# A change to a kernel

A Trainium2 kernel in raw Bass. Each change is traced through the code before it is run; then its result is given, and at the end why.

## The inputs

From the reference program:

~~~python
kernel_name = 'mk_gnn_resnorm_d2_gnn_r8_43d098'
~~~

The reference program's inputs, by name, type and shape:

~~~text
x: float32 [6250, 128]
src: int32 [100000]
dst: int32 [100000]
edge_attr_64: float32 [100000, 64]
edge_weight: float32 [100000]
L0_gnn_Wm: float32 [257, 128]
L0_gnn_bm: float32 [128]
L0_gnn_W1: float32 [256, 128]
L0_gnn_b1: float32 [128]
L0_gnn_W2: float32 [128, 128]
L0_gnn_b2: float32 [128]
L1_gnn_node_att_W: float32 [3, 128, 128]
L1_gnn_rel_att_W: float32 [3, 128, 128]
L1_gnn_rel_att_W1: float32 [3, 64, 128]
L1_gnn_rel_att_b1: float32 [3, 128]
L1_gnn_rel_att_W2: float32 [3, 128]
L1_gnn_rel_att_b2: float32 [3]
L1_gnn_node_fc_W: float32 [128, 128]
L1_gnn_node_fc_b: float32 [128]
L1_gnn_edge_fc_W: float32 [64, 64]
L1_gnn_edge_fc_b: float32 [64]
L1_gnn_out_fc_W: float32 [256, 128]
L1_gnn_out_fc_b: float32 [128]
L1_gnn_gate_W: float32 [128, 1]
L1_gnn_gate_b: float32 [1]
~~~

## The kernel

This version passes the check below. Parts that the changes do not touch are left out, as marked.

~~~python
from contextlib import ExitStack
import concourse.bass as bass
from concourse import mybir
F32 = mybir.dt.float32
I32 = mybir.dt.int32
BF16 = mybir.dt.bfloat16
F32R = mybir.dt.float32r
ALU = mybir.AluOpType
ACT = mybir.ActivationFunctionType
X = mybir.AxisListType.X
P = 128
N, E, D, DE, M = 6250, 100000, 128, 64, 3
# ... lines 13 to 17 left out
GJ = 4
NG = 8
IJ = GJ * NG
TAIL = 4
NBLK = -(-N // P)
CB = 7
CN = CB * P
NCH = NBLK // CB
NP = NBLK * P
ACCW = NP + W
# ... lines 28 to 39 left out
assert MAXIT * IJ + TAIL * GJ <= JP and NBLK == CB * NCH and NT < PAD_DST
GATE_BANKS = (7, 0, 1, 2, 3, 4)
class Count:
    def __init__(self, eng, sem, base=0):
        self.eng, self.sem, self.base, self.n = eng, sem, base, 0
# ... lines 45 to 48 left out
    def wait(self, n=None):
        self.eng.wait_ge(self.sem, self.base + (self.n if n is None else n))
    def link(self, ins):
        self.add(ins)
        self.wait()
# ... lines 54 to 69 left out
def tensors(nc, ctx):
# ... lines 71 to 74 left out
    t["ident"], t["shift"] = t["shift_ident"][:, 1:1 + P], t["shift_ident"][:, 0:P]
# ... lines 76 to 81 left out
    t["iota_c"] = sb("iota_c", [P, NBLK])
    t["end_idx"] = sb("end_idx", [P, NBLK], I32)
    t["tile_of_job"] = sb("tile_of_job", [P, JC], I32)
    t["hT"] = sb("hT", [P, ACCW])
    t["has_n"] = sb("has_n", [P, NBLK])
    t["gate_n"] = sb("gate_n", [P, NBLK])
    t["acc"] = sb("acc", [P, 5, ACCW])
# ... lines 89 to 91 left out
    t["banks"] = ctx.enter_context(nc.psum_tensor("banks", [P, 8, 512], F32))
# ... lines 93 to 105 left out
class RunsInput:
    def __init__(self, nc, ctx, new_sems, t):
        (self.edges_loaded, self.weights_loaded, self.x_loaded, self.out_weights_loaded, self.tables_stored) = new_sems.kept(
            "b_edges_loaded", "b_weights_loaded", "b_x_loaded", "b_out_weights_loaded", "b_tables_stored")
        self.gathered = new_sems.kept(*[f"b_gathered{s}" for s in range(RG)])
        self.ca = ca = region(nc, ctx, "b_region", 8190)
        self.cb = cb = Carve(t["acc"][:, 2:5, :].rearrange("p a b -> p (a b)"))
        self.H = cb(HB * ST16 * P).rearrange("p (k f) -> p k f", f=P)
        self.rows = cb(RG * G4).rearrange("p (s j f) -> p s j f", s=RG, j=GJ)
        self.idx, self.wgt, self.rst = ca(EP, I32), ca(EP), ca(EP)
# ... lines 116 to 125 left out
    def load_edges(self, sp, i):
        by_part = lambda ap, off: ap[off:off + EC].rearrange("(p k) -> p k", p=P)
        for to, src in ((self.idx, by_part(i["src"], 0)), (self.rst.bitcast(I32), by_part(i["dst"], 1)),
                        (self.sideI[:, 0:2], by_part(i["dst"], 0)[:, 0:2]),
                        (self.sideI[:, 2:4], by_part(i["dst"], 1 + EP)[:, 0:2]), (self.wgt, by_part(i["w"], 0))):
            sp.dma_start(to, src).then_inc(self.edges_loaded, 16)
    def load_feature_weights(self, sp, i):
        for to, src in ((self.wwb, i["ww"].partition_broadcast(P)), (self.weT[:, 0:DE], i["weT"]),
# ... lines 134 to 136 left out
            sp.dma_start(to, src).then_inc(self.weights_loaded, 16)
    def load_out_weights(self, sp, i):
        for to, src in ((self.att.rearrange("p (m f) -> p m f", m=M), i["attT"].rearrange("m j d -> j m d")),
                        (self.rel.rearrange("p (m f) -> p m f", m=M), i["relT"].rearrange("m j d -> j m d")),
                        (self.o1, i["outW"][0:D, :]), (self.o2, i["outW"][D:2 * D, :])):
            sp.dma_start(to, src).then_inc(self.out_weights_loaded, 16)
    def load_node_weights(self, sp, i):
        for to, src in ((self.wd, i["Wm"][0:D, :]), (self.w1a, i["W1"][0:D, :]), (self.w1b, i["W1"][D:2 * D, :]),
                        (self.w2n, i["W2"]), (self.bm, i["bm"]), (self.b2r, i["b2v"].partition_broadcast(P))):
            sp.dma_start(to, src).then_inc(self.x_loaded, 16)
    def gather(self, pool, d, g, j):
        s, k = g % RG, g * GJ + j
        pool.indirect_dma_start(self.rows[:, s, j, :], None, d["B"],
                                bass.IndirectOffsetOnAxis(self.idx[:, k:k + 1], 0)).then_inc(self.gathered[s], 16)
def phase_tables(nc, new_sems, t, i, d, runs):
    with ExitStack() as ctx:
        (ld, ldw, cst, ch, stt, peS, peR, peT, cpT, pb, bcp) = new_sems("a_loaded", "a_ws_loaded", "a_consts", "a_chain", "a_tiles_stored",
# ... lines 154 to 158 left out
        accf = t["acc"][:, :, :].rearrange("p a b -> p (a b)")
        ca = cb = Carve(accf)
# ... lines 161 to 182 left out
        bank = t["psum"]
        ident, ones = t["ident"], ca(P)
        block = ctx.enter_context(nc.Block())
        @block.gpsimd
        def _(pool):
# ... lines 188 to 192 left out
            c.add(nc.gpsimd.affine_select(out=ident[:, :], in_=ident[:, :], compare_op=ALU.not_equal, fill=1.0,
# ... lines 194 to 202 left out
            c.add(nc.gpsimd.iota(t["iota_c"][:, :], [[P, NBLK]], base=0, channel_multiplier=1,
# ... lines 204 to 207 left out
            pool.wait_ge(ch, CH_TJ)
# ... lines 209 to 218 left out
        def _(sp):
# ... lines 220 to 233 left out
            sp.wait_ge(ch, CH_REC)
# ... lines 235 to 242 left out
            sp.wait_ge(ch, CH_BASE)
# ... lines 244 to 249 left out
        def _(dve):
            c = Count(dve, ch)
# ... lines 252 to 301 left out
            for n, dst in enumerate((t["src_col"], t["rel_col"])):
                for half in range(2):
                    dve.wait_ge(peT, 2 + 2 * n + half)
                    nc.vector.tensor_copy(dst[:, half * 512:half * 512 + 512],
                                          bank[2 + half][:, :]).then_inc(cpT, 1)
        @block.tensor
        def _(pe):
# ... lines 309 to 319 left out
            pe.wait_ge(ch, CH_KM)
# ... lines 321 to 323 left out
            pe.wait_ge(ch, CH_KM + 2)
            for k in range(TC):
                last = nc.tensor.matmul(bank[2 + k // 4][:, k % 4 * P:k % 4 * P + P],
                                        rec[:, k, START:START + 1].to_broadcast([P, P]), ident[:, :],
# ... lines 328 to 331 left out
            pe.wait_ge(ch, CH_TJ + 3)
            nc.tensor.matmul(bank[0][0:JC, 0:P], base, ident[:, :], start=True, stop=True).then_inc(peT, 1)
            pe.wait_ge(ch, CH_BASE)
            for n, field in enumerate((job[:, :, SRC:SRC + P], rel)):
                for half in range(2):
                    if n:
                        pe.wait_ge(cpT, 2 * n - 1 + half)
                    for k in range(4):
                        last = nc.tensor.matmul(bank[2 + half][:, k * P:(k + 1) * P], field[:, half * 4 + k, :],
                                                ident[:, :], start=True, stop=True)
                    last.then_inc(peT, 1)
        @block.scalar
        def _(act):
            for c in range(NCH):
                act.wait_ge(pb, c + 1)
                if c >= 2:
                    act.wait_ge(bst[c % 2], 16 * (c // 2))
                k = 4 + c % 2 * 2
                nc.scalar.activation(bo[c % 2][:, 0:4 * P], bank[k][:, :], ACT.Copy)
                nc.scalar.activation(bo[c % 2][:, 4 * P:CN], bank[k + 1][:, 0:CN - 4 * P], ACT.Copy).then_inc(bcp, 1)
CH_KM = 12
CH_REC = CH_KM + 3 + 1
CH_TJ = CH_REC + 3 + 2 + JC + 1
CH_BASE = CH_TJ + 8 + 1
def group_bases(nc, ring, eng_type, q, count=GJ):
    at = q % NG * GJ
    _, v = nc.values_load_multi_w_load_instructions(
        ring[0:1, at:at + count], engines=[eng_type], min_val=0, max_val=N,
        skip_runtime_bounds_check_because="the table's entries are held to at most N when it is made")
    return v
def iterations(eng, t):
# ... lines 363 to 373 stand in the diff
    pool.wait_ge(idx_ready, NG)
    for q in range(NG):
        gathers(q)
        if q == 0:
            after_first()
    with pool.Fori(0, rest) as it:
        for q in range(NG):
# ... lines 381 to 398 stand in the diff
UC = NE // 2
assert PG == 2 * UNITS and NE == 2 * UC
MARK_AT, SEL_AT, COUNT_AT, STEP = 2, 0, 7, 2
SHIFT_AT, HAS_AT = 100, 105
PART_PE, PART_DVE, PART_STEP = 104, 108, 5
NC4 = -(-NBLK // 4)
def widths(c):
    z = min(4, NBLK - 4 * c)
    return z, z * P
def phase_runs(nc, new_sems, t, i, d, runs):
    with ExitStack() as ctx:
        (pre, pre2, ch, ex, flg, hse, tm, ra, dt, gc, ohd, sel, cnt, has, fxi, fxd, enT, enc, enb,
         hr, hrc, gd, h1, h1c, h2, h2d, xbd, owp, owc, ows) = new_sems(*["b_" + n for n in (
                "fold_product", "fold_copied", "chain", "extra_chain", "flag_rows",
                "setup_done", "mlp_product", "relu_done", "dots_done", "gates_copied", "owner_marked",
                "owner_rows", "owner_counted", "counts_shifted", "fix_index", "fix_done",
                "end_turned", "end_scanned", "end_turned_back", "has_rows", "has_copied", "part_done", "hidden",
                "hidden_copied", "hidden_out", "hidden_out_taken", "x_biased", "out_product", "out_copied",
                "out_stored")])
        fg, fsc = new_sems.kept("b_fix_gathered", "b_fix_stored")
        ld, wld, xl, owl, gat = (runs.edges_loaded, runs.weights_loaded, runs.x_loaded, runs.out_weights_loaded, runs.gathered)
        hst = new_sems(*[f"b_runs_stored{s}" for s in range(HB)])
        eld = new_sems("b_even_features_loaded", "b_odd_features_loaded")
        gst = new_sems(*[f"b_gates_stored{s}" for s in range(2)])
        ca, cb, rows, H = runs.ca, runs.cb, runs.rows, runs.H
        other = Carve(t["gate_col"][:, :, :].rearrange("p a b -> p (a b)"))
        rt = [[c(2 * G4) for _ in range(M)] for c in (cb, other)]
        wgt, rst, dF = runs.wgt, runs.rst, ca(EP + 1)
        dI = rst.bitcast(I32)
# ... lines 428 to 433 left out
        mine = ca(NBLK), ca(NBLK)
        later = ca(P)
        oh = [ca(P) for _ in range(2)]
        scr = ca(EP)
        cp = ca(2 * NBLK).rearrange("p (a b) -> p a b", a=2)
        cross, pen, single, fix = ca(1), ca(1), ca(1), ca(1)
        fixI = ca(1, I32)
        penrow, crossrow = ca(P), ca(P)
        total, prev = ca(NBLK), ca(NBLK)
        ctot, inn, fixrows, fixed = ca(P), ca(P), ca(P), ca(P)
        wd, w1a, w1b, w2n, bm, hb1, b2r = runs.wd, runs.w1a, runs.w1b, runs.w2n, runs.bm, runs.hb1, runs.b2r
        nhb1 = ca(1)
        hrep, G = cb(G4), cb(G4)
        att, rel, o1, o2, wout = runs.att, runs.rel, runs.o1, runs.o2, runs.wout
        xT = t["hT"]
        negH1 = t["acc"][:, 0, :]
        xb = t["acc"][:, 1, 0:NP].rearrange("p (b f) -> p b f", f=P)
        bank, banks = t["psum"], t["banks"]
        ident = t["ident"]
        two = lambda k, a, z: banks[:, k:k + 2, a:z]
        halves = lambda ap: ap.rearrange("p (h e) -> p h e", h=2)
        block = ctx.enter_context(nc.Block())
        LASTR = 2 * EP
        def all_stored(s):
            n = len(range(s, EP // ST16, HB))
            return 16 * (n + LASTST - 1 if (EP // ST16 - 1) % HB == s else n)
        def r_done(k):
            return 2 * k + 3 if k < EP - 1 else LASTR
        @block.gpsimd
        def _(pool):
# ... lines 464 to 472 stand in the diff
            for s in range(HB):
                pool.wait_ge(hst[s], all_stored(s))
            pool.indirect_dma_start(fixrows, None, d["runs"],
                                    bass.IndirectOffsetOnAxis(fixI[:, 0:1], 0)).then_inc(fg, 16)
            pool.wait_ge(fxd, 1)
            pool.indirect_dma_start(d["runs"], bass.IndirectOffsetOnAxis(fixI[:, 0:1], 0), fixed, None
                                    ).then_inc(fsc, 16)
            pool.wait_ge(fsc, 16)
        @block.sync
        def _(sp):
            sp.wait_ge(owc, 1)
            sp.dma_start(d["wout"], wout).then_inc(ows, 16)
            for b in range(EP // ST16):
                s = b % HB
                steps = ST16 if b < EP // ST16 - 1 else ST16 // LASTST
                for a in range(0, ST16, steps):
                    sp.wait_ge(ch, r_done(ST16 * b + a + steps - 1))
                    sp.dma_start(d["runs"][0:EC, :].rearrange("(p k) f -> p k f", p=P)
                                 [:, ST16 * b + a:ST16 * b + a + steps, :],
                                 H[:, s * ST16 + a:s * ST16 + a + steps, :]).then_inc(hst[s], 16)
                if b == 1:
                    sp.wait_ge(runs.tables_stored, (1 + 1 + 1 + GJ + 1) * 16)
                    sp.dma_start(xb.rearrange("p b f -> p (b f)"), i["xrow"]).then_inc(xl, 16)
            for s in range(HB):
                sp.wait_ge(hst[s], all_stored(s))
            sp.wait_ge(xl, 7 * 16)
        @block.tensor
        def _(pe):
# ... lines 501 to 506 left out
            nc.tensor.matmul(bank[2][:, 0:P], cross.to_broadcast([P, P]), ident[:, :], start=True, stop=True)
            nc.tensor.matmul(bank[2][:, P:2 * P], pen.to_broadcast([P, P]), ident[:, :], start=True, stop=True
# ... lines 509 to 518 left out
            def mlp(u):
                pe.wait_ge(eld[u // UC % 2], 16 * (u // UC // 2 + 1))
                for m in range(M):
# ... lines 522 to 528 left out
                    last.then_inc(tm, 1)
# ... lines 530 to 552 left out
            def shifted_counts():
                pe.wait_ge(cnt, NBLK)
                view = bank[0][:, 0:2 * NBLK].rearrange("p (a b) -> p a b", a=2)
                nc.tensor.matmul(view, t["shift"], cp, start=True, stop=True)
                nc.tensor.matmul(bank[0][0:1, 2 * NBLK:4 * NBLK], ident[:, P - 1:P], cp, start=True, stop=True
                                 ).then_inc(has, 1)
            def node_part(c):
# ... lines 560 to 566 left out
                for k in range(z):
                    nc.tensor.matmul(bank[0][:, k * P:(k + 1) * P],
                                     t["has_n"][:, 4 * c + k:4 * c + k + 1].to_broadcast([P, P]), ident[:, :],
# ... lines 570 to 579 left out
            for g in range(PG):
# ... lines 581 to 585 left out
                if 0 <= b < NBLK and off == 0:
# ... lines 587 to 596 left out
            pe.wait_ge(ch, LASTR)
            nc.tensor.transpose(bank[0][:, 0:P], H[:, (EP - 1) % (HB * ST16), :], ident[:, :]).then_inc(enT, 1)
            pe.wait_ge(enc, 1)
            nc.tensor.transpose(bank[1][:, 0:P], inn, ident[:, :]).then_inc(enb, 1)
        @block.scalar
        def _(act):
# ... lines 603 to 609 left out
            def relus(u):
                for m in range(M):
                    n = M * u + m
                    act.wait_ge(tm, n + 1)
# ... lines 614 to 617 left out
            def store(u):
                act.wait_ge(gc, u + 1)
                to = d["gates"][2 * u * GJ:2 * (u + 1) * GJ, :].rearrange("(h t) (m e) -> h m t e", h=2, m=M)
                for h in range(2):
                    act.dma_start(to[h], gout[u % 2][h * W:h * W + M, :].rearrange("m (t e) -> m t e", t=GJ)
                                  ).then_inc(gst[u % 2], 16)
            act.wait_ge(owp, 1)
            nc.scalar.activation(wout, bank[3][:, :], ACT.Copy, scale=1.0 / 3.0).then_inc(owc, 1)
            relus(0)
            act.wait_ge(ows, 16)
            for g in range(PG):
# ... lines 629 to 648 left out
                if 0 <= c < NC4 and off == 2:
                    z, n = widths(c)
                    act.wait_ge(h1, c + 1)
                    nc.scalar.activation(negH1[:, c * G4:c * G4 + n], bank[2][:, 0:n], ACT.Identity, bias=nhb1, scale=-1.0
# ... lines 653 to 657 left out
        def _(dve):
# ... lines 659 to 691 left out
            def extra(g):
                b, off = divmod(g - MARK_AT, STEP)
                if 0 <= b < NBLK and off == 0:
                    mark_owner(b)
                b, off = divmod(g - COUNT_AT, STEP)
                if 0 <= b < NBLK and off == 0:
# ... lines 698 to 707 left out
            def step(k):
                s, j = k // GJ % RG, k % GJ
                if j == 0:
                    dve.wait_ge(gat[s], 64 * (k // (GJ * RG) + 1))
                nc.vector.scalar_tensor_tensor(rows[:, s, j, :], wwb, wgt[:, k:k + 1], rows[:, s, j, :],
                                               ALU.mult, ALU.add).then_inc(ch, 1)
            def run(k):
# ... lines 715 to 718 left out
                dve.wait_ge(ch, 2 * k + 1)
                n = HB * ST16
                nc.vector.scalar_tensor_tensor(H[:, k % n, :], H[:, (k - 1) % n, :], rst[:, k:k + 1], rows[:, s, j, :],
                                               ALU.add, ALU.max).then_inc(ch, 1)
# ... lines 723 to 734 left out
            def has_edges():
                dve.wait_ge(cnt, NBLK)
                dve.wait_ge(has, 1)
                c.link(nc.vector.scalar_tensor_tensor(total, cp[:, 0, :], float(EP), cp[:, 1, :], ALU.mult, ALU.add))
                turned = bank[0][:, 0:4 * NBLK].rearrange("p (n a b) -> p n a b", n=2, a=2)
                c.link(nc.vector.tensor_copy(cp, turned[:, 0, :, :]))
                c.link(nc.vector.tensor_tensor(cp[0:1, :, 1:NBLK], cp[0:1, :, 1:NBLK], turned[0:1, 1, :, 0:NBLK - 1],
# ... lines 742 to 780 left out
def hold(eng):
    eng.nop(nofuse=True)
def blocks_view(bank, a, z):
    return bank[:, 0:(z - a) * P].rearrange("p (b f) -> p b f", f=P)
def phase_nodes0(nc, new_sems, t, i, d):
    with ExitStack() as ctx:
        (wld, ert, erc, p1, mx, p2, va, ask, root, sh, ln, xt, xtc, hp, hpc, st, ch) = new_sems(*["n_" + n for n in (
                "weights_loaded", "rows_turned", "rows_copied", "hidden_product", "hidden_bounded", "out_product",
# ... lines 789 to 793 left out
        gat = new_sems.kept(*[f"n_rows_gathered{c}" for c in range(NC4)])
        ca = region(nc, ctx, "n_region", 8190)
        cb = Carve(t["acc"][:, 2:5, :].rearrange("p a b -> p (a b)"))
# ... lines 797 to 801 left out
        ends = cb(NBLK * P).rearrange("p (b f) -> p b f", f=P)
# ... lines 803 to 808 left out
        negH1 = t["acc"][:, 0, :]
        xb = t["acc"][:, 1, 0:NP].rearrange("p (b f) -> p b f", f=P)
        x1T = t["hT"]
        bank, banks = t["psum"], t["banks"]
        OUT = [bank[3], bank[7]]
        H = banks[:, 5:7, 0:2 * (P + 1)].rearrange("p a (b f) -> p a b f", f=P + 1)
        ident = t["ident"]
# ... lines 816 to 818 left out
        def _(sp):
# ... lines 820 to 826 left out
            def store_x1(c):
                z, n = widths(c)
                sp.wait_ge(ln, c + 1)
# ... lines 830 to 839 left out
        def _(pool):
            for b in range(NBLK):
                if b % 4 == 0 and b // 4 >= 3:
                    pool.wait_ge(ert, b // 4 - 2)
                pool.indirect_dma_start(ends[:, b, :], None, d["runs"],
                                        bass.IndirectOffsetOnAxis(t["end_idx"][:, b:b + 1], 0)).then_inc(gat[b // 4], 16)
# ... lines 846 to 850 left out
        def _(pe):
            pe.wait_ge(wld, 5 * 16)
            def turn_rows(c):
                z, n = widths(c)
                pe.wait_ge(gat[c], 16 * z)
                if c >= 2:
                    pe.wait_ge(erc, c - 1)
                for k in range(z):
                    last = nc.tensor.transpose(bank[c % 2][:, k * P:(k + 1) * P], ends[:, 4 * c + k, :], ident[:, :])
                last.then_inc(ert, 1)
            def hidden(c):
                z, n = widths(c)
                pe.wait_ge(erc, c + 1)
                if c:
                    pe.wait_ge(mx, c)
                nc.tensor.matmul(bank[2][:, 0:n], w1b, aggT[c % 2][:, 0:n], start=True, stop=True).then_inc(p1, 1)
            def out(c):
                z, n = widths(c)
                pe.wait_ge(mx, c + 1)
                if c >= 2:
                    pe.wait_ge(va, c - 1)
# ... lines 872 to 875 left out
            def turn_x1(c):
                z, n = widths(c)
                pe.wait_ge(ln, c + 1)
                if c:
                    pe.wait_ge(xtc, c)
                for k in range(z):
                    last = nc.tensor.transpose(bank[4][:, k * P:(k + 1) * P], x1[c % 2][:, k, :], ident[:, :])
# ... lines 883 to 892 left out
            def turn_gates(*which):
                for s, b in enumerate(GATE_BANKS):
                    if b in which:
                        for k in range(4):
                            nc.tensor.transpose(bank[b][:, k * P:(k + 1) * P], jg[:, s % 2 * 4 + k, s // 2, :], ident[:, :])
            for n in range(-3, NC4 + 2):
# ... lines 899 to 908 left out
                if n == NC4 - 2:
                    pe.wait_ge(jgs, 16 * JC)
                    pe.wait_ge(mx, NC4)
                    turn_gates(0, 1, 2)
                if n == NC4 - 1:
                    pe.wait_ge(va, NC4)
# ... lines 915 to 918 left out
        def _(act):
            act.wait_ge(wld, 5 * 16)
            act.wait_ge(st, 1)
# ... lines 922 to 927 left out
            def square_root(c):
                z, n = widths(c)
                act.wait_ge(ask, c + 1)
                nc.scalar.activation(std[c % 2][:, 0:z], mv[c % 2][:, 0:z, 1], ACT.Sqrt, bias=eps).then_inc(root, 1)
            def norm(c):
# ... lines 933 to 937 left out
                for k in range(z):
                    last = nc.scalar.activation(x1[c % 2][:, k, :], v[c % 2][:, k, :], ACT.Identity,
                                                bias=nmean[c % 2][:, k:k + 1], scale=std[c % 2][:, k:k + 1])
                last.then_inc(ln, 1)
# ... lines 942 to 954 left out
        def _(dve):
            c_ = Count(dve, ch)
            nc.vector.memset(eps, EPS).then_inc(st, 1)
            nc.vector.memset(t["hT"][:, NP:ACCW], 0.0).then_inc(st, 1)
            nc.vector.memset(t["acc"][:, 2:5, :].rearrange("p a b -> p (a b)")[:, (JC * M + NBLK) * P:3 * ACCW], 0.0
                             ).then_inc(st, 1)
            dve.wait_ge(wld, 5 * 16)
            def bound_hidden(c):
# ... lines 963 to 966 left out
                nc.vector.tensor_tensor(hid[c % 2][:, 0:n], bank[2][:, 0:n], negH1[:, c * G4:c * G4 + n], ALU.max
                                        ).then_inc(mx, 1)
            def stats_of(c):
                z, n = widths(c)
                dve.wait_ge(p2, c + 1)
                if c >= 2:
                    dve.wait_ge(ln, c - 1)
                nc.vector.tensor_tensor(v[c % 2][:, 0:z, :], blocks_view(OUT[c % 2], 0, z), xb[:, 4 * c:4 * c + z, :],
                                        ALU.add).then_inc(va, 1)
                dve.wait_ge(va, c + 1)
                for k in range(z):
                    c_.add(nc.vector.bn_stats(stats[c % 2][:, k, :], v[c % 2][:, k, :]))
                c_.wait()
                for k in range(z):
                    last = nc.vector.bn_aggr(mv[c % 2][:, k, :], stats[c % 2][:, k, :])
                last.then_inc(ask, 1)
            def shift(c):
                z, n = widths(c)
                dve.wait_ge(root, c + 1)
                c_.link(nc.vector.reciprocal(std[c % 2][:, 0:z], std[c % 2][:, 0:z]))
                nc.vector.scalar_tensor_tensor(nmean[c % 2][:, 0:z], mv[c % 2][:, 0:z, 0], -1.0, std[c % 2][:, 0:z],
                                               ALU.mult, ALU.mult).then_inc(sh, 1)
            def copy_h_rows(c):
# ... lines 990 to 993 left out
                to = hrow[c % 2].rearrange("p (a b f) -> p a b f", a=2, f=P)
                gate = t["gate_n"][:, 4 * c:4 * c + z]
                if z == 4:
                    nc.vector.tensor_copy(gate.rearrange("p (a b) -> p a b", a=2), H[:, :, :, P])
                    last = nc.vector.tensor_tensor(to, H[:, :, :, 0:P],
                                                   fcbr.unsqueeze(1).unsqueeze(1).to_broadcast([P, 2, 2, P]), ALU.add)
                else:
                    nc.vector.tensor_copy(gate, H[:, 0, 0:z, P])
                    last = nc.vector.tensor_tensor(to[:, 0, 0:z, :], H[:, 0, 0:z, 0:P],
# ... lines 1003 to 1014 left out
def one_hot(nc, t, table, col, out):
    rel = table[:, bass.ds(col, GJ)].unsqueeze(2).to_broadcast([P, GJ, W])
    return nc.vector.tensor_tensor(out, t["iota_w"][:, :].unsqueeze(1).to_broadcast([P, GJ, W]), rel, ALU.is_equal)
def phase_edges(nc, new_sems, t, i, d):
    with ExitStack() as ctx:
        (zero, idxr, tp, hc, wn, sT, pn, mn, sl, lkp, vv, rf, ex, fa, pt, wt, bw, ohs, res, pwl, owl, rpd, hcp, hcc, gsd, ug, ad, sc, ch) = new_sems(
            *["d_" + n for n in (
                "zeroed", "idx_ready", "rows_turned", "rows_copied", "windows_copied", "scores", "penalty", "lowest",
                "picks", "links_picked", "bounds_spread", "reference", "exp_done", "factor_done", "weights_turned",
                "weights_copied", "gate_weights", "one_hot", "rescaled", "fc_loaded", "out_weights_loaded", "carried_reference", "h_columns", "h_columns_copied", "gates_done", "sums", "windows_added", "scan_chain", "chain")])
        gat = new_sems.kept(*[f"d_gathered{q}" for q in range(NG)])
        rl = new_sems("d_rel_of_first_half_loaded", "d_rel_of_last_half_loaded")
        lk, = new_sems("d_links_loaded")
        bl = new_sems(*[f"d_bases_loaded{k}" for k in range(NG // 2)])
        ca = region(nc, ctx, "d_region", 9588)
        rows = ca(IJ * P).rearrange("p (s f) -> p s f", f=P)
        idx = ca(IJ, I32)
# ... lines 1032 to 1047 left out
        blk = ca(GJ)
        start = ca(16)
        bank, banks = t["psum"], t["banks"]
        TURNED, SCORES, WEIGHTS, BOUNDS = bank[0], bank[1], bank[2], bank[3]
        ident, pick = t["ident"], t["pick"]
        acc = t["acc"]
        U = [bank[k].rearrange("p (k j w) -> p k j w", k=4, j=GJ) for k in (4, 6)]
        Z = [bank[k][:, 0:P] for k in (5, 7)]
        UZ = [banks[:, k:k + 2, :].rearrange("p b n -> p (b n)")[:, 0:5 * P]
              .rearrange("p (k j w) -> p k j w", k=5, j=GJ) for k in (4, 6)]
        block = ctx.enter_context(nc.Block())
        CREDIT = NG
        LEAD = 4
        half = NG // 2
        assert TAIL == half
        def over_groups(eng, body):
            for q in range(-LEAD, 0):
                body(0, q, NG)
            last = iterations_but_one(eng, t)
            with eng.Fori(0, last) as it:
                for q in range(NG):
                    body(it, q, NG + NG)
            for q in range(NG + TAIL):
                body(last, q, NG + TAIL)
        def lap(q):
            return q // NG + 1
        @block.gpsimd
        def _(pool):
            def credit():
# ... lines 1077 to 1083 stand in the diff
            sp.dma_start(gb2, i["b2"].partition_broadcast(P)).then_inc(pwl, 16)
            sp.dma_start(fc, i["fc"]).then_inc(pwl, 16)
            sp.dma_start(fcb, i["fcb"]).then_inc(pwl, 16)
            sp.dma_start(links[:, 0:2 * JP], d["link"].partition_broadcast(P)).then_inc(lk, 16)
            nit = iterations(sp, t)
            def load_rel(it, h):
                sp.wait_ge(rf, it * NG + (half * (h + 1) - NG + CREDIT))
                hold(sp)
                sp.dma_start(relr[:, half * h:half * (h + 1), :].rearrange("p s e -> p (s e)"),
                             d["rel"][:, bass.ds(it * (NG * P) + half * h * P, half * P)].unsqueeze(1)
                             .to_broadcast([GJ, W, half * P])).then_inc(rl[h], 16)
            def load_bases(it, k):
                sp.wait_ge(ad, it * (NG * GJ) + (2 * (k + 1) - NG + CREDIT) * GJ)
                hold(sp)
                sp.dma_start(bases[0:1, 2 * k * GJ:2 * (k + 1) * GJ],
                             d["base"].rearrange("(a n) -> a n", a=1)[:, bass.ds(it * IJ + 2 * k * GJ, 2 * GJ)]
                             ).then_inc(bl[k], 16)
            with sp.Fori(0, nit) as it:
                for h in range(2):
                    load_rel(it, h)
                    load_bases(it, 2 * h)
                    load_bases(it, 2 * h + 1)
            load_rel(nit, 0)
            load_bases(nit, 0)
            load_bases(nit, 1)
            sp.wait_ge(rl[0], nit * 16 + 16)
            sp.wait_ge(rl[1], nit * 16)
            for k in range(NG // 2):
                sp.wait_ge(bl[k], nit * 16 + (16 if k < TAIL // 2 else 0))
            sp.wait_ge(idxr, nit * NG + TAIL)
# ... lines 1114 to 1119 left out
        def _(pe):
# ... lines 1121 to 1129 left out
            def turn_rows(it, q):
                s = q % NG
                pe.wait_ge(gat[s], it * 64 + 64 * lap(q))
                pe.wait_ge(hc, it * NG + (q - 1 + 1 + CREDIT))
                for j in range(GJ):
                    last = nc.tensor.transpose(TURNED[:, j * P:(j + 1) * P], rows[:, s * GJ + j, :], ident[:, :])
                last.then_inc(tp, 1)
# ... lines 1137 to 1150 left out
            def turn_weights(it, q):
                pe.wait_ge(ex, it * NG + (q + 1 + CREDIT))
                pe.wait_ge(wt, it * NG + (q - 1 + 1 + CREDIT))
                nc.tensor.transpose(WEIGHTS[:, 0:P], PT[q % 2], ident[:, :]).then_inc(pt, 1)
            def sums(it, q):
# ... lines 1156 to 1159 left out
                for j in range(GJ):
                    nc.tensor.matmul(U[q % 2][:, :, j, :], rows[:, s * GJ + j, :], wts[q % 2][:, j, :, :],
# ... lines 1162 to 1165 left out
                last.then_inc(ug, 1)
            def group(it, q, end):
# ... lines 1168 to 1175 left out
                if q >= 0:
                    sums(it, q)
            over_groups(pe, group)
        @block.scalar
        def _(act):
            act.wait_ge(pwl, 3 * 16)
            for s, b in enumerate(GATE_BANKS):
                m, half = s // 2, s % 2
                nc.scalar.activation(t["gate_col"][:, m, half * 512:half * 512 + 512], bank[b][:, :], ACT.Sigmoid,
# ... lines 1185 to 1195 left out
            def copy_rows(it, q):
                act.wait_ge(tp, it * NG + (q + 1 + CREDIT))
                act.wait_ge(sT, it * NG + (q - 2 + 1 + CREDIT))
                nc.scalar.activation(hs[q % 2], TURNED, ACT.Copy, scale=-1.0).then_inc(hc, 1)
# ... lines 1200 to 1214 left out
            def rescale(it, q):
# ... lines 1216 to 1220 left out
                w = acc[0:1, 4, bass.ds(base[0], 1)]
                nc.scalar.activation(w, w, ACT.Copy, scale=fac[q % 4][0:1, :]).then_inc(res, 1)
                w = acc[:, 0, bass.ds(base[0], 1)]
                nc.scalar.activation(w, w, ACT.Copy, scale=fac[q % 4]).then_inc(res, 1)
            def penalty(it, q):
                s = q % NG
                act.wait_ge(rl[s // (NG // 2)], it * 16 + 16 * lap(q))
                act.wait_ge(mn, it * NG + (q - 2 + 1 + CREDIT))
                nc.scalar.activation(pen[q % 2], relr[:, s, :], ACT.Square, bias=wneg, scale=ROOT).then_inc(pn, 1)
            def copy_weights(it, q):
                act.wait_ge(pt, it * NG + (q + 1 + CREDIT))
                act.wait_ge(ug, it * NG + (q - 2 + 1 + CREDIT))
                nc.scalar.activation(wts[q % 2][:, :, 0, :], WEIGHTS[:, 0:P].rearrange("p (j w) -> p j w", j=GJ),
                                     ACT.Copy).then_inc(wt, 1)
            def weigh(it, q):
                act.wait_ge(rf, it * NG + (q + 1 + CREDIT))
                act.wait_ge(pt, it * NG + (q - 2 + 1 + CREDIT))
                nc.scalar.activation(PT[q % 2], low[q % 2], ACT.Exp, bias=ref[q % 2], scale=-1.0).then_inc(ex, 1)
# ... lines 1239 to 1242 left out
                nc.scalar.activation(fac[q % 4], rp[q % 2], ACT.Exp, bias=vals[q % 2][:, 0:1], scale=-1.0
# ... lines 1244 to 1259 left out
        def _(dve):
            c = Count(dve, ch)
            nc.vector.tensor_copy(idx, t["src_col"][:, 0:IJ]).then_inc(idxr, NG)
# ... lines 1263 to 1275 left out
            nc.vector.memset(acc[:, 0:2, :], 0.0).then_inc(zero, 1)
            nc.vector.memset(acc[:, 2:5, :].rearrange("p a b -> p (a b)")[:, 0:(JC * M + NBLK) * P], 0.0
# ... lines 1278 to 1289 left out
            def picks(it, q):
                s = q % NG
                dve.wait_ge(rl[s // (NG // 2)], it * 16 + 16 * lap(q))
# ... lines 1293 to 1295 left out
            def gate_weights(it, q):
                col = it * IJ + q * GJ
                dve.wait_ge(ug, it * NG + (q - 2 + 1 + CREDIT))
# ... lines 1299 to 1322 left out
            def add_windows(it, q):
# ... lines 1324 to 1326 left out
                    two_bases[:] = group_bases(nc, bases, mybir.EngineType.DVE, q, 2 * GJ)
                base = two_bases[q % 2 * GJ:(q % 2 + 1) * GJ]
                at = it * (NG * GJ) + (q + CREDIT) * GJ
                dve.wait_ge(res, it * (2 * NG) + 2 * (q + 1))
                dve.wait_ge(ug, it * NG + (q + 1 + CREDIT))
                for j in range(GJ):
                    if j:
                        dve.wait_ge(ad, at + j)
                    w = acc[:, :, bass.ds(base[j], W)]
                    nc.vector.tensor_tensor(w, w, UZ[q % 2][:, :, j, :], ALU.add).then_inc(ad, 1)
            def next_indices(it, q):
                s = q % NG * GJ
                for k in range(half):
                    dve.wait_ge(gat[q % NG + k], it * 64 + 64 * lap(q))
                hold(dve)
                nc.vector.tensor_copy(idx[:, s:s + half * GJ],
                                      t["src_col"][:, bass.ds(it * IJ + (q * GJ + IJ), half * GJ)]).then_inc(idxr, half)
            def group(it, q, end):
                if 0 <= q + 3 < end:
                    lowest(it, q + 3)
                    picks(it, q + 3)
                if 0 <= q + 1 < end:
                    gate_weights(it, q + 1)
                if 0 <= q + 2 < end:
                    references(it, q + 2)
                if q % half == 0 and 0 <= q < end - NG:
                    next_indices(it, q)
                if q >= 0:
                    add_windows(it, q)
# ... lines 1356 to 1363 stand in the diff
        ost = new_sems("g_even_stored", "g_odd_stored")
        ca = region(nc, ctx, "g_region", 7000)
        K = 1 + M
# ... lines 1367 to 1374 stand in the diff
        sA, sB, r, v = ([v3(ca(G4)) for _ in range(2)] for _ in range(4))
        y = [v3(cb(G4)) for _ in range(2)]
        stats = [ca(4 * 6).rearrange("p (b s) -> p b s", b=4) for _ in range(2)]
        mv = [ca(4 * 2).rearrange("p (b s) -> p b s", b=4) for _ in range(2)]
        std = [ca(4) for _ in range(2)]
        bank = t["psum"]
        ident = t["ident"]
        acc = t["acc"]
        block = ctx.enter_context(nc.Block())
        rows_of = lambda ap, c, z: ap[c * G4:c * G4 + z * P, :].rearrange("(b p) f -> p b f", p=P)
# ... lines 1385 to 1397 stand in the diff
                    sp.wait_ge(va, c - 2)
                sp.dma_start(h[c % 3][:, 0:z, :], rows_of(d["h"], c, z)).then_inc(hl[c % 3], 16)
                sp.dma_start(x1[c % 3][:, 0:z, :].rearrange("p b f -> p (b f)"), d["x1"][c, :, 0:n]).then_inc(hl[c % 3], 16)
            for c in range(3):
                load(c)
            for c in range(NC4):
                z, n = widths(c)
                if c + 3 < NC4:
                    load(c + 3)
                sp.wait_ge(ln, c + 1)
                sp.dma_start(rows_of(out, c, z), y[c % 2][:, 0:z, :]).then_inc(ost[c % 2], 16)
            for s in range(2):
                sp.wait_ge(ost[s], 16 * len(range(s, NC4, 2)))
        @block.gpsimd
        def _(pool):
            pool.wait_ge(cf, 1)
            for n in range(-2, NC4 - 1):
                if n + 1 >= 0:
                    c, s = n + 1, (n + 1) % 3
                    z, _ = widths(c)
                    pool.wait_ge(hl[s], 32 * (c // 3 + 1))
                    nc.gpsimd.tensor_tensor(x1[s][:, 0:z, :], x1[s][:, 0:z, :], col(cx, c, z), ALU.mult).then_inc(xm, 1)
                if n + 2 < NC4:
                    c = n + 2
                    z, _ = widths(c)
                    pool.wait_ge(sa, c + 1)
                    nc.gpsimd.tensor_tensor(sB[c % 2][:, 0:z, :], sB[c % 2][:, 0:z, :],
                                            ob.unsqueeze(1).to_broadcast([P, z, P]), ALU.add).then_inc(bb, 1)
                    pool.wait_ge(bb, c + 1)
                    nc.gpsimd.tensor_tensor(sB[c % 2][:, 0:z, :], sB[c % 2][:, 0:z, :], sA[c % 2][:, 0:z, :], ALU.add
                                            ).then_inc(bi, 1)
                if n + 1 >= 0:
                    c, s = n + 1, (n + 1) % 3
                    z, _ = widths(c)
                    pool.wait_ge(xm, c + 1)
                    pool.wait_ge(hm, c + 1)
                    nc.gpsimd.tensor_tensor(h[s][:, 0:z, :], h[s][:, 0:z, :], x1[s][:, 0:z, :], ALU.add).then_inc(mx, 1)
        @block.tensor
        def _(pe):
# ... lines 1437 to 1443 stand in the diff
                    blk = slice((4 * c + b) * P, (4 * c + b + 1) * P)
                    for k in range(K):
# ... lines 1446 to 1463 stand in the diff
                z, n = widths(c)
                act.wait_ge(pr, c + 1)
                act.wait_ge(zr, min(c + 1, 2))
                if c >= 2:
                    act.wait_ge(rl, c - 1)
# ... lines 1469 to 1475 stand in the diff
                s = c % 3
                act.wait_ge(cf, 1)
                act.wait_ge(hl[s], 32 * (c // 3 + 1))
                for b in range(z):
                    last = nc.scalar.activation(h[s][:, b, :], h[s][:, b, :], ACT.Copy, scale=chh[:, 4 * c + b:4 * c + b + 1])
                last.then_inc(hm, 1)
            def relu(c):
                z, n = widths(c)
                act.wait_ge(pm, c + 1)
                if c >= 2:
                    act.wait_ge(va, c - 1)
                for k in range(z):
                    last = nc.scalar.activation(r[c % 2][:, k, :], sA[c % 2][:, k, :], ACT.Relu,
                                                scale=cu[:, 4 * c + k:4 * c + k + 1])
                last.then_inc(rl, 1)
            def square_root(c):
                z, n = widths(c)
                act.wait_ge(ask, c + 1)
                nc.scalar.activation(std[c % 2][:, 0:z], mv[c % 2][:, 0:z, 1], ACT.Sqrt, bias=eps).then_inc(root, 1)
            for n in range(-2, NC4 + 1):
                if 0 <= n - 1 < NC4:
                    square_root(n - 1)
                if n + 2 < NC4:
                    scale(n + 2)
                if 0 <= n + 1 < NC4:
                    scale_h(n + 1)
                    relu(n + 1)
        @block.vector
        def _(dve):
# ... lines 1505 to 1520 stand in the diff
                z, n = widths(c)
                dve.wait_ge(bi, c + 1)
# ... lines 1523 to 1534 stand in the diff
                z, n = widths(c)
                dve.wait_ge(rl, c + 1)
                dve.wait_ge(mx, c + 1)
                if c >= 2:
                    dve.wait_ge(ln, c - 1)
                nc.vector.tensor_tensor(v[c % 2][:, 0:z, :], r[c % 2][:, 0:z, :], h[c % 3][:, 0:z, :], ALU.add
                                        ).then_inc(va, 1)
                dve.wait_ge(va, c + 1)
                for k in range(z):
                    c_.add(nc.vector.bn_stats(stats[c % 2][:, k, :], v[c % 2][:, k, :]))
                c_.wait()
                for k in range(z):
                    last = nc.vector.bn_aggr(mv[c % 2][:, k, :], stats[c % 2][:, k, :])
                last.then_inc(ask, 1)
            def norm(c):
                z, n = widths(c)
                dve.wait_ge(root, c + 1)
                c_.link(nc.vector.reciprocal(std[c % 2][:, 0:z], std[c % 2][:, 0:z]))
                if c >= 2:
                    dve.wait_ge(ost[c % 2], 16 * (c // 2))
                for k in range(z):
                    last = nc.vector.tensor_scalar(y[c % 2][:, k, :], v[c % 2][:, k, :], mv[c % 2][:, k, 0:1],
                                                   std[c % 2][:, k:k + 1], ALU.subtract, ALU.mult)
                last.then_inc(ln, 1)
            for n in range(-1, NC4 + 1):
                if 0 <= n + 1 < NC4:
                    join(n + 1)
                if 0 <= n < NC4:
# ... lines 1563 to 1565 left out
def build(nc, i, out):
    def dram(name, shape, dt=F32):
        return nc.dram_tensor("d_" + name, shape, dt).ap()
    d = dict(tiles=dram("tiles", [TC * P, TW]), B=dram("src_product", [NP, P]),
# ... lines 1570 to 1572 left out
             x1=dram("x1", [NC4, P, G4]), h=dram("h", [NP, P]), rel=dram("rel", [GJ, JP * P // GJ]), link=dram("link", [2 * JP], BF16))
    new_sems = Semaphores(nc)
# ... lines 1575 to 1587 left out
def kernel(x, src, dst, edge_attr_64, edge_weight, L0_gnn_Wm, L0_gnn_bm, L0_gnn_W1, L0_gnn_b1, L0_gnn_W2, L0_gnn_b2,
# ... lines 1589 to 1599 left out
    arrays = dict(
# ... lines 1601 to 1603 left out
        xT=a(np.concatenate([a(x), np.zeros((NP - N, D), f32)]).T),
        xrow=a(np.concatenate([a(x), np.zeros((NP - N, D), f32)]).reshape(NBLK, P, D).transpose(1, 0, 2).reshape(P, NBLK * D)),
# ... lines 1606 to 1615 left out
    out = nc.dram_tensor("out", [NP, D], F32, kind="ExternalOutput").ap()
# ... lines 1617 to 1619 left out
~~~

## The check

Each version is built for the chip and then run in the instruction-level simulator with its race detector on. The run must end, and the outputs must be finite and agree with the reference within bounds. A version can fail by a data race, a semaphore race, a deadlock, NaN or inf, wrong values, a read of memory that it has not written, or a refusal by the build. The simulator fills memory that was never written with NaN and refuses most reads of bytes that still belong to an earlier tile. The race detector takes semaphore waits and drains, with what follows from them, as order. Queue order serves between TensorE's matmuls and transposes, except in the row-tile case below; on another engine it does not order a compute instruction's write after an earlier compute instruction's read, whatever the distance. It also counts as data races, when nothing orders them, two engines on one PSUM bank and 32-partition quadrant, reads included; two matmuls from different row tiles of one tiling mode into one bank and quadrant; and two Pool instructions in which different Q7 cores both read or both write the same 16 partitions, the cores being counted from each operand's start partition. A wait on an engine's compute instruction covers its earlier compute instructions. Most reads of SBUF or PSUM bytes last written under another tensor's name are refused, padding included.

## Change 1, to the kernel above

~~~diff
--- before.py
+++ after.py
@@ -363,11 +363,11 @@
     return eng.value_load(t["nit"][0:1, 0:1], min_val=MINIT, max_val=MAXIT)
 def iterations_but_one(eng, t):
     return eng.value_load(t["nit"][0:1, 1:2], min_val=MINIT - 1, max_val=MAXIT - 1)
-def gather_rows(nc, pool, t, table, idx, rows, idx_ready, rows_used, rows_turned, gathered, after_first):
+def gather_rows(nc, pool, t, table, idx, rows, idx_ready, rows_used, rows_turned, weights_turned, gathered, after_first):
     rest = iterations_but_one(pool, t)
-    def gathers(q):
+    def gathers(q, part=range(GJ)):
         hold(pool)
-        for j in range(GJ):
+        for j in part:
             s = q * GJ + j
             pool.indirect_dma_start(rows[:, s, :], None, table,
                                     bass.IndirectOffsetOnAxis(idx[:, s:s + 1], 0)).then_inc(gathered[q], 16)
@@ -381,18 +381,22 @@
             pool.wait_ge(rows_turned, it * NG + (NG + q - LAG + 1 + NG))
             pool.wait_ge(idx_ready, it * NG + (NG + q + 1))
             pool.wait_ge(rows_used, it * NG + (NG + q + 1))
-            gathers(q)
+            gathers(q, range(0, GJ // 2))
+            pool.wait_ge(weights_turned, it * NG + (NG + q - LAGW + 1 + NG))
+            gathers(q, range(GJ // 2, GJ))
     for q in range(TAIL):
         pool.wait_ge(idx_ready, rest * NG + (NG + q + 1))
         pool.wait_ge(rows_used, rest * NG + (NG + q + 1))
         gathers(q)
 RG = 6
-LAG = 4
+LAG = 3
+LAGW = 6
 ST16 = 16
 LASTST = 4
 AHEAD = 3
 HB = 3
-LEASH = 8
+LEASH = 4
+LOOKS_FROM = 12
 NE = 8
 NEC = -(-PG // NE)
 UNITS = PG // 2
@@ -464,9 +468,14 @@
             for g in range(AHEAD, PG):
                 if g >= RG:
                     pool.wait_ge(ch, r_done(4 * (g - RG) + 3))
-                if g >= LEASH + 2:
-                    pool.wait_ge(dt, (g - LEASH) // 2)
+                u = g // 2
                 for j in range(GJ):
+                    if u > LEASH and (g % 2, j) == (0, 0):
+                        pool.wait_ge(dt, u - LEASH)
+                    if u >= LOOKS_FROM and (g % 2, j) == (0, 3):
+                        pool.wait_ge(tm, M * u - 4)
+                    if u >= LOOKS_FROM and (g % 2, j) == (1, 2):
+                        pool.wait_ge(tm, M * u - 3)
                     runs.gather(pool, d, g, j)
             new_sems.clear_ended()
             pool.wait_ge(fxi, 1)
@@ -1077,7 +1086,7 @@
                 for n, (s, per) in enumerate([(hc, 1), (tp, 1), (wn, 1), (sT, 1), (pn, 1), (mn, 1), (sl, 1), (vv, 1),
                                               (rf, 1), (ex, 1), (fa, 1), (pt, 1), (wt, 1), (bw, 1), (ug, 1), (ad, GJ)]):
                     nc.gpsimd.memset(start[:, n:n + 1], 0.0).then_inc(s, per * CREDIT)
-            gather_rows(nc, pool, t, d["h"], idx, rows, idxr, ug, tp, gat, credit)
+            gather_rows(nc, pool, t, d["h"], idx, rows, idxr, ug, tp, pt, gat, credit)
             new_sems.clear_ended()
         @block.sync
         def _(sp):
@@ -1356,8 +1365,8 @@
             over_groups(dve, group)
 def phase_nodes1(nc, new_sems, t, i, d, out):
     with ExitStack() as ctx:
-        (zl, zt, zr, gs, cf, pr, sa, bb, bi, pm, rl, hm, va, ask, root, ln, xm, mx, st, half, ch) = new_sems(*["g_" + n for n in (
-            "sums_loaded", "sums_turned", "sums_inverted", "gate", "coefficients", "products",
+        (zt, zr, gs, cf, pr, sa, bb, bi, pm, rl, hm, va, ask, root, ln, xm, mx, st, half, ch) = new_sems(*["g_" + n for n in (
+            "sums_turned", "sums_inverted", "gate", "coefficients", "products",
             "scaled", "bias_added", "scaled_joined", "products_joined", "relu_done", "h_scaled", "rest_added", "root_asked",
             "root_done", "normed", "x1_scaled", "mixed", "eps", "third_joined", "chain")])
         hl = new_sems(*[f"g_h_loaded{s}" for s in range(3)])
@@ -1367,8 +1376,7 @@
         w, ob, gb = t["wout"], t["outb"], t["gb"]
         eps = ca(1)
         gate, cu, chh, cx = (ca(NBLK) for _ in range(4))
-        zrow = [ca(P) for _ in range(2)]
-        rz = ca(K * NBLK).rearrange("p (k b) -> p k b", k=K)
+        rz = ca(K * NBLK).rearrange("p (b k) -> p b k", k=K)
         cb = Carve(t["hT"][:, :])
         v3 = lambda ap: ap.rearrange("p (b f) -> p b f", f=P)
         h, x1 = ([v3(cb(G4)) for _ in range(3)] for _ in range(2))
@@ -1385,13 +1393,8 @@
         col = lambda ap, c, z: ap[:, 4 * c:4 * c + z].unsqueeze(2).to_broadcast([P, z, P])
         def bank_of(c, b, k):
             return bank[c % 2 * 4 + b][:, k * P:(k + 1) * P]
-        def load_sums(eng, k):
-            eng.dma_start(zrow[k // 2][k % 2 * NBLK:(k % 2 + 1) * NBLK, :],
-                          acc[k:k + 1, 4, 0:NP].rearrange("p (b e) -> p b e", e=P)).then_inc(zl, 16)
         @block.sync
         def _(sp):
-            load_sums(sp, 0)
-            load_sums(sp, 1)
             def load(c):
                 z, n = widths(c)
                 if c >= 3:
@@ -1437,7 +1440,7 @@
             def products(c):
                 z, n = widths(c)
                 if c == 1:
-                    pe.wait_ge(zr, 1)
+                    pe.wait_ge(zr, 2)
                 if c >= 2:
                     pe.wait_ge(pm, c - 1)
                 for b in range(z):
@@ -1446,18 +1449,17 @@
                         last = nc.tensor.matmul(bank_of(c, b, k), acc[:, k, blk], w[:, k * P:(k + 1) * P],
                                                 start=True, stop=True)
                 last.then_inc(pr, 1)
+            def turn_sums(a, z):
+                for b in range(a, z):
+                    last = nc.tensor.transpose(bank[7][:, K * b:K * (b + 1)], acc[0:K, 4, b * P:(b + 1) * P], ident[0:K, 0:K])
+                last.then_inc(zt, 1)
+            turn_sums(0, 4)
             products(0)
-            pe.wait_ge(zl, 16 * K)
-            for s in range(2):
-                last = nc.tensor.transpose(bank[7][:, s * 2 * NBLK:(s + 1) * 2 * NBLK], zrow[s][0:2 * NBLK, :],
-                                           ident[0:2 * NBLK, 0:2 * NBLK])
-            last.then_inc(zt, 1)
+            turn_sums(4, NBLK)
             for c in range(1, NC4):
                 products(c)
         @block.scalar
         def _(act):
-            load_sums(act, 2)
-            load_sums(act, 3)
             nc.scalar.activation(gate, t["gate_n"][:, :], ACT.Sigmoid, bias=gb).then_inc(gs, 1)
             act.wait_ge(st, 1)
             def scale(c):
@@ -1469,7 +1471,7 @@
                 for b in range(z):
                     for k, to in ((0, sA), (1, sB)):
                         last = nc.scalar.activation(to[c % 2][:, b, :], bank_of(c, b, k), ACT.Copy,
-                                                    scale=rz[:, k, 4 * c + b:4 * c + b + 1])
+                                                    scale=rz[:, 4 * c + b, k:k + 1])
                 last.then_inc(sa, 1)
             def scale_h(c):
                 z, n = widths(c)
@@ -1505,16 +1507,18 @@
             c_ = Count(dve, ch)
             nc.vector.memset(eps, EPS).then_inc(st, 1)
             dve.wait_ge(zt, 1)
-            c_.link(nc.vector.tensor_scalar(rz, bank[7][:, 0:K * NBLK].rearrange("p (k b) -> p k b", k=K), 0.5, None,
-                                            ALU.max))
-            nc.vector.reciprocal(rz[:, :, 0:4], rz[:, :, 0:4]).then_inc(zr, 1)
-            nc.vector.reciprocal(rz[:, :, 4:NBLK], rz[:, :, 4:NBLK]).then_inc(zr, 1)
+            sums = bank[7][:, 0:K * NBLK].rearrange("p (b k) -> p b k", k=K)
+            c_.link(nc.vector.tensor_scalar(rz[:, 0:4, :], sums[:, 0:4, :], 0.5, None, ALU.max))
+            nc.vector.reciprocal(rz[:, 0:4, :], rz[:, 0:4, :]).then_inc(zr, 1)
             dve.wait_ge(gs, 1)
             c_.link(nc.vector.tensor_tensor(cu, gate, t["has_n"][:, :], ALU.mult))
             c_.add(nc.vector.tensor_tensor(chh, gate, cu, ALU.subtract))
             c_.add(nc.vector.tensor_scalar(cx, gate, -1.0, 2.0, ALU.mult, ALU.add))
             c_.wait()
             nc.vector.memset(stats[0][:, 0, :], 0.0).then_inc(cf, 1)
+            dve.wait_ge(zt, 2)
+            c_.link(nc.vector.tensor_scalar(rz[:, 4:NBLK, :], sums[:, 4:NBLK, :], 0.5, None, ALU.max))
+            nc.vector.reciprocal(rz[:, 4:NBLK, :], rz[:, 4:NBLK, :]).then_inc(zr, 1)
             dve.wait_ge(zr, 2)
             h_ = Count(dve, half)
             def join(c):
@@ -1523,12 +1527,12 @@
                 done = []
                 for b in range(z):
                     done.append(h_.add(nc.vector.scalar_tensor_tensor(
-                        sB[c % 2][:, b, :], bank_of(c, b, 2), rz[:, 2, 4 * c + b:4 * c + b + 1], sB[c % 2][:, b, :],
+                        sB[c % 2][:, b, :], bank_of(c, b, 2), rz[:, 4 * c + b, 2:3], sB[c % 2][:, b, :],
                         ALU.mult, ALU.add)))
                 for b in range(z):
                     h_.wait(done[b])
                     last = nc.vector.scalar_tensor_tensor(
-                        sA[c % 2][:, b, :], bank_of(c, b, 3), rz[:, 3, 4 * c + b:4 * c + b + 1], sB[c % 2][:, b, :],
+                        sA[c % 2][:, b, :], bank_of(c, b, 3), rz[:, 4 * c + b, 3:4], sB[c % 2][:, b, :],
                         ALU.mult, ALU.add)
                 last.then_inc(pm, 1)
             def stats_of(c):
~~~

### Trace

1. The hunks, in order.
 - `gather_rows`: new parameter `weights_turned`; `gathers` takes a `part` of the four columns.
 - Its loop: two gathers, then a wait on `weights_turned`, then two more. LAG goes 4 to 3, LAGW = 6 is new, LEASH goes 8 to 4, LOOKS_FROM = 12 is new.
 - `phase_runs`, Pool: waits on `dt` and `tm` placed between single gathers.
 - `phase_edges`: passes `pt` as `weights_turned`.
 - `phase_nodes1`: semaphore `zl`, the `zrow` tiles and `load_sums` go; `rz` is now laid out (b k).
 - PE: `products(1)` waits `zr` 2; `turn_sums` transposes `acc[0:K, 4, ...]` straight into bank 7, in two parts around `products(0)`.
 - ACT: loads go and the `rz` index changes.
 - DVE: `rz` is made in two parts, after `zt` 1 and `zt` 2; `join` indexes change.

2. Gather loop counts, with NG = 8 and CREDIT = 8. `pool.wait_ge(weights_turned, it * NG + (NG + q - LAGW + 1 + NG))` at it = 0, q = 0 asks pt >= 11, which is credit 8 plus three groups, so group 2 has been turned. The gather being held is for group 8. Does group 2's weight turn need group 8's rows? PE leads by at most 4 groups (`LEAD = 4`), so it has needed rows up to about group 6. At q = 7 the wait is 18, group 9, and the gather held is group 15. For the last loop trip, it = rest-1, q = 7, the wait names group rest*8+1, whose rows were issued earlier in the same trip at q = 1; the tail bodies on PE run to NG + TAIL, so the turn occurs. No cycle is found.

3. `rows_turned` with LAG 3: it = 0, q = 0 asks tp >= 8 + 6, so group 5 is turned before group 8's gather. PE turns group 5 within its lead, needing rows of group 5 and `hc` of group 4. At it = rest-1, q = 7 the group is rest*8+4, gathered at q = 4 of that trip. Closed.

4. Does splitting the gather lose the overwrite guard? The first half goes after `rows_used` >= it*8+q+9, which is credit 8 plus sums of group q, so slot q is free for all four columns before either half. The second half keeps that earlier wait on the same queue. `gathered[q]` still gets 4 x 16 = 64 per lap, as `turn_rows` expects. The index column waits also come first. Closed.

5. `phase_runs` waits. The old one at g was `(g - 8) // 2`; the new one is u - 4 with u = g // 2, the same value, taken on even g only, from u = 5 (g = 10), and the old also began at g = 10. `tm` at u = 12, (0, 3): 32, and (1, 2): 33, with M = 3. That is the second and third product of unit 10, while Pool is gathering groups 24 and 25. Can unit 10's product need those gathers? `mlp(u)` as printed waits on `eld`; the pacing around it in the PE loop is in left-out lines, so this stays undecided. The shape is a lag of two units behind the gathers, which by itself shows no cycle.

6. `phase_nodes1`, data of the transposes. `acc[0:K, 4, b*P:(b+1)*P]` is [4, 128], identity [4, 4], output [128, 4] at columns 4b..4b+3 of bank 7; 49 blocks give 196 of 512 columns. Both operands start at partition 0 and are fp32. `acc` plane 4 was written by the earlier phase under its own tensor, with a Block ending between. The (b k) view of `rz` and of `sums` agree, and ACT and `join` index `rz[:, 4c+b, k]`. Values agree.

7. Order of PE against DVE on bank 7. PE issues:
 `turn_sums(0, 4)` (zt = 1), `products(0)`, `turn_sums(4, NBLK)` (zt = 2).
 DVE issues `dve.wait_ge(zt, 1)` then
 `c_.link(nc.vector.tensor_scalar(rz[:, 0:4, :], sums[:, 0:4, :], 0.5, None, ALU.max))`, reading bank 7 columns 0..15 on 128 partitions.
 Question: what keeps PE's second batch, 45 transposes into bank 7 columns 16..195, from meeting that read? `products(0)` has c = 0: neither `if c == 1` nor `if c >= 2` applies, so it takes no wait. `turn_sums` itself holds no wait. Its operands, `acc` and `ident`, are loaded before the block. The first PE wait is `pe.wait_ge(zr, 2)` in `products(1)`, after the second batch. So no semaphore path leads from the DVE read to those writes, and the DVE wait of 1 covers only the first four transposes.

8. Do the disjoint columns save it? The Trainium skill's page on PSUM says that a TensorE write and a VectorE read on one bank and 32-partition quadrant at once collide even at disjoint columns, and that guarding goes by bank and quadrant. All outputs cover 128 partitions, hence all four quadrants. The check counts such a pair as a data race. Could `products(0)`, 16 matmuls into banks 0..3, put time between them? Time is not an order, and between two engines the detector takes only semaphore waits and drains, with what follows from them. The old code had a single `zt` increment after both transposes into bank 7 and a wait of `zr` 1 before `products(1)`; the read was bracketed. That bracket now holds only for the second part.

9. The rest of this phase. DVE's second read waits `zt` 2; `products(1)`, which writes banks 4..7, waits `zr` 2, incremented after that read. ACT's `scale(0)` waits `zr` 1 and reads `rz` blocks 0..3, while DVE later writes blocks 4 and up: disjoint SBUF. For `scale(1)` the wait is 2. DVE's path to `zt` 2 waits on `gs`, which ACT raises first of all, so no deadlock. Removed `zl` waits took with them only the ordering of the loads that are gone.

10. Weighing. The gather waits and LEASH change close or leave only hidden pacing. The bank 7 pair is unordered on every schedule: the DVE read of columns 0..15 against PE's transposes of blocks 4 to 48. The forecast is a data race reported as a PSUM bank conflict.

Verdict before the run: it fails with a data race (chance of passing: 5 in 100).

### Result

The version failed with a data race.

~~~text
PsumBankConflict: PSUM bank conflict (core 0): PE WRITE(banks) and the earlier DVE READ(banks) both use PSUM bank 7, partitions 0-31, and nothing orders them: the earlier instruction is DVE instruction #4871 and engine PE is only synchronized with DVE instructions through #4869.
Prior Instruction I-16699 : DVE TensorScalarPtr wait:S[g_sums_turned]>=1 out=[dt.float32@g_region_set+197:[[7000, 128], [1, 16]]] in=[dt.float32@banks_set+3584:[[4096, 128], [1, 16]], 0.5] op0=AluOpType.max reverse0=False op1=AluOpType.bypass reverse1=False apply_transpose=False is_tensor_scalar_addr=False is_scalar_tensor_tensor=False is_tensor_tensor_scan=False negate_second_output=False  update:S[g_chain]++1
Current Instruction I-16145 :  PE Matmult out=[dt.float32@banks_set+3600:[[4096, 128], [1, 4]]] in=[dt.float32@shift_ident_set+1:[[129, 4], [1, 4]], dt.float32@acc_set+25728:[[31520, 4], [1, 128]]] start_tensor_calc=True stop_tensor_calc=True is_transpose=True tile_size=(32, 128) tile_position=(0, 0) 
  F
~~~

## Trying a fix

Steps 7 and 8 found it: PE's transpose at banks+3600 (block 4, column 16) lacks order after DVE #4871, which reads from banks+3584; PE knows DVE only through #4869. The message breaks off at "F". `turn_sums(4, NBLK)` needs a wait on `zr` 1, the increment following that read.

~~~diff
--- before.py
+++ after.py
@@ -1456,4 +1456,5 @@
             turn_sums(0, 4)
             products(0)
+            pe.wait_ge(zr, 1)
             turn_sums(4, NBLK)
             for c in range(1, NC4):
~~~

The first reciprocal raises `zr` to 1 after `c_.link` has waited for the read, so all 45 later transposes follow it. No cycle arises: that increment needs only `zt` 1, raised before `products(0)`, which takes no wait. The second read still waits on `zt` 2, and `products(1)` on `zr` 2. The remaining risk is a later fault that this stop hid, in the new `rz` layout or in left-out lines; it looks small. Chance of passing: 90 in 100.

The patched version passed the check.

The run confirms that the wait on `zr` 1 closes the conflict and that no further fault stops the check; the patched version was not run on a chip. The patch cures the fault. Besides ordering the second batch after the read, it holds that batch behind the first reciprocal, which touches only `rz`. PE could instead wait for `ch` 1, which the message shows the read itself raising (`update:S[g_chain]++1`); that variant was not run. The gather and LEASH hunks ran too, but no run tested one alone.

## Why change 1 failed

The deciding rule is in the check, and the Trainium skill's PSUM page agrees: two engines on one bank and 32-partition quadrant need an order, even at disjoint columns. In the original, one `zt` increment followed both transposes, and `zr` 1 held `products(1)`.

A chip would be harmed when the accesses overlap: that page measures a collision error and wrong read data. That overlap here was not run.

The trace in hindsight. Steps 7 and 8 decided it, and they hold: the pair, the bank and the missing wait match the message.

Step 5 stayed open because the pacing around `mlp(u)` is in left-out lines. The patched version keeps those `dt` and `tm` waits and the split gathers and passes, so the simulator met no deadlock there. Step 2's "up to about group 6" rests on `LEAD` and left-out lines of PE's `group`. The trace named no second fault, and the run showed none.

To carry over. When one batch of PE writes to a PSUM bank is split so that another engine reads the first part early, check that semaphore waits or drains order that read before the second part's writes, or that the read and those writes share no bank and 32-partition quadrant; disjoint columns are not enough.
